# Two-layer network: selective state-space scan, attention, and routed expert feed-forward layers

A Trainium2 kernel in raw Bass, and a series of changes to it. Each change is traced through the code, then its result is given.

The kernel keeps 2048 tokens of width 128 in `x_tok` and runs `stage1`, a gated state-space scan with a routed expert layer, and then `stage3`, an attention layer with its own experts. `stage1` works in four chunks of 512 tokens: `prolog` prepares a chunk, 32 scan items per chunk pass through `partA` to `partE`, and `epilog`, `gates` and `ffn` finish it. `prolog`, `epilog`, `gates` and `ffn` are Python generators that the loop over `k` resumes between the scan items, so the three kinds of work are interleaved on the engines. Each engine has a `Lane` whose `do` instructions add 1 to its semaphore, and the returned marks become the waits of later instructions. Dictionaries such as `P` and lists such as `f6` and `b7` carry the marks that guard reused buffers and PSUM banks.

## The inputs

The reference program's inputs, by name, type and shape:

~~~text
L0_attn_x: float32 [1, 2048, 128]
L0_attn_in_proj_w: float32 [128, 512]
L0_attn_conv_w: float32 [256, 1, 4]
L0_attn_conv_b: float32 [256]
L0_attn_x_proj_w: float32 [256, 33]
L0_attn_dt_w: float32 [1, 256]
L0_attn_dt_b: float32 [256]
L0_attn_A_log: float32 [256, 16]
L0_attn_D_param: float32 [256]
L0_attn_out_proj_w: float32 [256, 128]
L0_ffn_shared_w1: float32 [512, 128]
L0_ffn_shared_w2: float32 [128, 512]
L0_ffn_experts_w1: float32 [8, 512, 128]
L0_ffn_experts_w2: float32 [8, 128, 512]
L0_ffn_gate_w: float32 [8, 128]
L1_attn_Wq_w: float32 [128, 128]
L1_attn_Wq_b: float32 [128]
L1_attn_Wk_w: float32 [128, 128]
L1_attn_Wk_b: float32 [128]
L1_attn_Wv_w: float32 [128, 128]
L1_attn_Wv_b: float32 [128]
L1_attn_convq_w: float32 [128, 128, 3]
L1_attn_convq_b: float32 [128]
L1_attn_convk_w: float32 [128, 128, 3]
L1_attn_convk_b: float32 [128]
L1_attn_qproj_w: float32 [128, 256]
L1_attn_qproj_b: float32 [128]
L1_attn_kproj_w: float32 [128, 256]
L1_attn_kproj_b: float32 [128]
L1_attn_tau1_w: float32 [256, 1, 3]
L1_attn_tau1_b: float32 [256]
L1_attn_tau2_w: float32 [16, 256, 1]
L1_attn_tau2_b: float32 [16]
L1_attn_del1_w: float32 [256, 1, 3]
L1_attn_del1_b: float32 [256]
L1_attn_del2_w: float32 [16, 256, 1]
L1_attn_del2_b: float32 [16]
L1_attn_out_w: float32 [128, 128]
L1_attn_out_b: float32 [128]
L1_ffn_W1: float32 [8, 128, 512]
L1_ffn_b1: float32 [8, 512]
L1_ffn_W2: float32 [8, 512, 128]
L1_ffn_b2: float32 [8, 128]
~~~

## The kernel

This version passes the check below. Parts that the changes do not touch are left out, as marked.

~~~python
from contextlib import ExitStack
import concourse.bass as bass
import numpy as np
from concourse import mybir
ALU = mybir.AluOpType
ACT = mybir.ActivationFunctionType
AX = mybir.AxisListType
F32 = mybir.dt.float32
BF16 = mybir.dt.bfloat16
T = 2048
NB = T // 128
NE = 8
NH = 16
TQ = 1024
E20 = float(np.float32(np.exp(20.0)))
LOG1P = [0.9999999992732804, -0.49999981737027194, 0.3333256943206084, -0.24987395019953507,
         0.1989154870228832, -0.16108664975266748, 0.12425163151193669, -0.08253601410389311,
         0.04155808633524785, -0.013445002542276745, 0.002037716592261226]
class Lane:
    def __init__(self, name, sem):
        self.name, self.sem, self.count, self.seen, self.items = name, sem, 0, {}, []
    def wait(self, *marks):
        for m in marks:
            if m is None:
                continue
            if isinstance(m, list):
                self.wait(*m)
                continue
            sem, value = m
            if self.seen.get(sem.name, 0) < value:
                self.seen[sem.name] = value
                self.items.append(lambda e, s=sem, v=value: e.wait_ge(s, v))
    def do(self, fn, *marks):
        self.wait(*marks)
        self.count += 1
        self.items.append(lambda e, s=self.sem: fn(e).then_inc(s, 1))
        return (self.sem, self.count)
    def quiet(self, fn, *marks):
        self.wait(*marks)
        self.items.append(lambda e: fn(e))
    def play(self, e):
        for item in self.items:
            item(e)
def iter_chain(*gens):
    for g in gens:
        yield from g
class Loads:
    def __init__(self, sem):
        self.sem, self.count = sem, 0
    def start(self, lane, out, in_, *marks):
        lane.wait(*marks)
        self.count += 16
        lane.items.append(lambda e: e.dma_start(out, in_).then_inc(self.sem, 16))
    def mark(self):
        return (self.sem, self.count)
def build(nc, A, out):
    with ExitStack() as ctx:
        def sem(name):
            return ctx.enter_context(nc.semaphore(name))
        pe, act, dve, pool, sp = (Lane(n, sem("s_" + n)) for n in ("pe", "act", "dve", "pool", "sp"))
        lanes = (pe, act, dve, pool, sp)
        used = [0]
        def sb(name, shape, dt=F32, stack=ctx):
            return stack.enter_context(nc.sbuf_tensor(name, shape, dt))
        def loads(name):
            return Loads(sem(name))
        def scratch(name, shape, dt):
            return nc.dram_tensor(name, shape, dt, kind="Internal").ap()
        PS = ctx.enter_context(nc.psum_tensor("PS", [128, 8, 512], F32))
        def bank(i, n=1):
            return PS[:, i, :] if n == 1 else PS[:, i:i + n, :].rearrange("p a b -> p (a b)")
        def meet():
            marks = [(x.sem, x.count) for x in lanes if x.count]
            for x in lanes:
                x.wait(*marks)
        x_tok = sb("x_tok", [128, NB, 128])
        xnT = sb("xnT", [128, T + 2])
        XN = xnT[:, 1:T + 1]
        ident = sb("ident", [128, 128])
        identb = sb("identb", [128, 128], BF16)
        cst = sb("cst", [128, 4])
        st6 = sb("st6", [128, NB, 6])
        mv = sb("mv", [128, NB, 2])
        rstd = sb("rstd", [128, NB])
        mhalf = sb("mhalf", [128, NB])
        d_x = loads("d_x")
        d_a = loads("d_a")
        d_f = loads("d_f")
        xv = A["L0_attn_x"].rearrange("o (b p) d -> p (o b) d", p=128)
        d_x.start(sp, x_tok[:, :, :], xv)
        c0 = pool.do(lambda e: e.memset(ident[:, :], 0.0))
        c1 = pool.do(lambda e: e.affine_select(out=ident[:, :], in_=ident[:, :], compare_op=ALU.not_equal, fill=1.0,
                                               base=0, pattern=[[-1, 128]], channel_multiplier=1), c0)
        c2 = pool.do(lambda e: e.memset(mhalf[:, :], -0.5))
        c3 = dve.do(lambda e: e.memset(xnT[:, 0:1], 0.0))
        c4 = dve.do(lambda e: e.memset(xnT[:, T + 1:T + 2], 0.0))
        c_const = [c1, c2, c3, c4]
        def mm(o, l, r, start, stop, *marks, sig=False):
            f = pe.do if sig else pe.quiet
            return f(lambda e: e.matmul(o, l, r, start=start, stop=stop), *marks)
        W = {nm: sb("w_" + nm + "1", [128, 128]) for nm in ("Wq", "Wk", "Wv", "out")}
        W.update({nm: sb("w_" + nm, [128, 3, 128]) for nm in ("convq", "convk")})
        W.update({nm: sb("w_" + nm, [128, 2, 128]) for nm in ("qproj", "kproj")})
        cols = sb("cols", [128, 8])
        t1w = sb("t1w", [128, 2, 2, 4])
        t2w = sb("t2w", [128, 2, 128])
        d2w = sb("d2w", [128, 2, 16])
        bb = sb("bb", [128, 2, 128])
        d_w = loads("d_w")
        def load_weights():
            for nm in ("Wq", "Wk", "Wv", "out"):
                d_w.start(sp, W[nm][:, :], A[f"L1_attn_{nm}_w"])
            for nm in ("convq", "convk"):
                d_w.start(sp, W[nm][:, :, :], A[f"L1_attn_{nm}_w"])
            for nm in ("qproj", "kproj"):
                d_w.start(sp, W[nm][:, :, :], A[f"L1_attn_{nm}_w"].rearrange("(g p) n -> p g n", p=128))
            d_w.start(sp, cols[:, :], A["cols"])
            d_w.start(sp, t1w[:, :, :, :], A["t1w"])
            d_w.start(sp, t2w[:, :, :], A["L1_attn_tau2_w"].rearrange("(p g) n -> p g n", g=2))
            d_w.start(sp, d2w[:, :, :], A["L1_attn_del2_w"].rearrange("(p g) n -> p g n", g=2))
            d_w.start(sp, bb[:, 0, :], A["L1_attn_Wv_b"].partition_broadcast(128))
            d_w.start(sp, bb[:, 1, :], A["L1_attn_out_b"].partition_broadcast(128))
        def stage1(ph):
            def sa(name, shape, dt=F32):
                return sb(name, shape, dt, ph)
            sel = sa("sel", [96, 32, 128], BF16)
            w_in = sa("w_in", [128, 512])
            w_cv = sa("w_cv", [128, 2, 4])
            w_cb = sa("w_cb", [128, 2])
            w_xp = sa("w_xp", [128, 2, 33])
            w_dt = sa("w_dt", [33, 256])
# ... lines 132 to 138 left out
            f_g = sa("f_g", [128, 8])
            hl = sa("hl", [128, 32])
            C = 512
            NA, NR, NW, NP = 6, 3, 5, 4
            xn1 = sa("xn1", [128, 4, 128])
            xin = sa("xin", [128, 2, C + 3])
            cv = sa("cv", [128, 2, C])
            row = sa("row", [33, C])
            s16 = sa("s16", [32, C], BF16)
            sr1 = sa("sr1", [32, C])
            vv = sa("vv", [128, C])
            pp_, yy = cv[:, 0, :], cv[:, 1, :]
            U = [sa(f"U{i}", [128, 2, C]) for i in range(3)]
            ZS = [sa(f"ZS{i}", [128, 2, C]) for i in range(2)]
            DL = [sa(f"DL{i}", [128, 2, C]) for i in range(2)]
            DU = [sa(f"DU{i}", [128, 2, C]) for i in range(2)]
            S3 = [sa(f"S3{i}", [96, C], BF16) for i in range(2)]
            ab = [sa(f"ab{i}", [128, C])[:, :] for i in range(NA)]
            rb = [sa(f"rb{i}", [128, C])[:, :] for i in range(NR)]
            wb = [sa(f"wb{i}", [128, C])[:, :] for i in range(NW)]
            pb = [sa(f"pb{i}", [128, C])[:, :] for i in range(NP)]
            Bb = [sa(f"Bb{i}", [128, C])[:, :] for i in range(3)]
            Cb = [sa(f"Cb{i}", [128, C])[:, :] for i in range(3)]
            TH = [sa(f"TH{i}", [128, C])[:, :] for i in range(4)]
            HB = [sa(f"HB{i}", [128, C])[:, :] for i in range(8)]
# ... lines 164 to 168 left out
            G = sa("G", [128, 4, 8])
            mx = sa("mx", [128, 4, 4])
            d_a.start(sp, w_in[:, :], A["L0_attn_in_proj_w"])
            d_a.start(sp, w_cv[:, :, :], A["L0_attn_conv_w"].rearrange("(g p) o k -> p g (o k)", p=128))
            d_a.start(sp, w_cb[:, :], A["L0_attn_conv_b"])
            d_a.start(sp, w_xp[:, :, :], A["L0_attn_x_proj_w"].rearrange("(g p) n -> p g n", p=128))
            d_a.start(sp, w_dt[32:33, :], A["L0_attn_dt_w"])
            d_a.start(sp, w_db[:, :], A["L0_attn_dt_b"])
            d_a.start(sp, w_al[:, :, :], A["L0_attn_A_log"].rearrange("(g p) n -> p g n", p=128))
            d_a.start(sp, w_D[:, :], A["L0_attn_D_param"])
            d_a.start(sp, w_out[:, :, :], A["L0_attn_out_proj_w"].rearrange("(g p) n -> p g n", p=128))
            d_f.start(sp, f_g[:, :], A["L0_ffn_gate_w"])
            d_f.start(sp, f_w1[:, 0, :], A["L0_ffn_shared_w1"])
            d_f.start(sp, f_w1[:, 1:9, :], A["L0_ffn_experts_w1"].rearrange("e d h -> d e h"))
            d_f.start(sp, f_w2[:, 0, :, :], A["L0_ffn_shared_w2"].rearrange("(k p) d -> p k d", p=128))
            for x in range(8):
                d_f.start(sp, f_w2[:, 1 + x, :, :], A["L0_ffn_experts_w2"][x].rearrange("(k p) d -> p k d", p=128))
            wa, wf = d_a.mark(), d_f.mark()
            load_weights()
            z0 = dve.do(lambda e: e.memset(xin[:, :, 0:3], 0.0))
            mA = act.do(lambda e: e.activation(Am[:, :], w_al[:, :, :].rearrange("p g n -> p (g n)"), ACT.Exp), wa)
            mA = act.do(lambda e: e.mul(Am[:, :], Am[:, :], -1.0), mA)
            b7 = [None]
            P = {}
            def norm(tc, xn, st, mark, bk, bfree_, free_xn):
                b0 = 4 * tc
                for b in range(4):
                    m = dve.do(lambda e, b=b: e.bn_stats(st6[:, st + b, :], x_tok[:, b0 + b, :]), mark)
                yield
                for b in range(4):
                    m2 = dve.do(lambda e, b=b: e.bn_aggr(mv[:, st + b, :], st6[:, st + b, :]), m)
                m = dve.do(lambda e: e.tensor_scalar(rstd[:, st:st + 4], mv[:, st:st + 4, 1], 1e-5, None, ALU.add), m2)
                m = pool.do(lambda e: e.tensor_tensor(rstd[:, st:st + 4], rstd[:, st:st + 4], mhalf[:, 0:4], ALU.pow),
                            m, c2)
                yield
                yield
                for b in range(4):
                    n = dve.do(lambda e, b=b: e.tensor_scalar(xn[:, b, :], x_tok[:, b0 + b, :],
                                                              mv[:, st + b, 0:1], rstd[:, st + b:st + b + 1],
                                                              ALU.subtract, ALU.mult), m, free_xn)
                yield
                for b in range(4):
                    t = pe.do(lambda e, b=b: e.transpose(bank(bk)[:, b * 128:(b + 1) * 128], xn[:, b, :],
                                                         ident[:, :]), n, bfree_[0], c1)
                m = act.do(lambda e: e.activation(XN[:, 512 * tc:512 * tc + 512], bank(bk), ACT.Copy), t)
                bfree_[0] = m
                yield
                return m, t
            pm = dict(s16=None, cv=None, xin=None, row=None, vv=None, yy=None, pp=None, sr=None, xn=None)
            def prolog(tc):
                ts = slice(512 * tc, 512 * tc + 512)
                Ux, Zx, Dx, Vx, Sx = U[tc % 3], ZS[tc % 2], DL[tc % 2], DU[tc % 2], S3[tc % 2]
                ln, pm["xn"] = yield from norm(tc, xn1, 4 * (tc % 2), d_x.mark(), 7, b7, pm["xn"])
                if tc:
                    for g in range(2):
                        z = dve.do(lambda e, g=g: e.tensor_copy(xin[:, g, 0:3], xin[:, g, C:C + 3]), pm["cv"])
                else:
                    z = z0
                mc = []
                for g in range(2):
                    t = mm(bank(7), w_in[:, 128 * g:128 * g + 128], XN[:, ts], True, True, wa, ln, b7[0], sig=True)
                    b7[0] = act.do(lambda e, g=g: e.activation(xin[:, g, 3:3 + C], bank(7), ACT.Copy), t, pm["cv"], z)
                    yield
                    m = dve.do(lambda e, g=g: e.tensor_scalar(cv[:, g, :], xin[:, g, 0:C], w_cv[:, g, 0:1],
                                                              w_cb[:, g:g + 1], ALU.mult, ALU.add),
                               b7[0], z, pm["silu"] if tc else None, pm["pp"])
                    for j in range(1, 4):
                        yield
                        m = dve.do(lambda e, g=g, j=j: e.scalar_tensor_tensor(
                            out=cv[:, g, :], in0=xin[:, g, j:j + C], scalar=w_cv[:, g, j:j + 1], in1=cv[:, g, :],
                            op0=ALU.mult, op1=ALU.add), m)
                    mc.append(m)
                pm["cv"] = m
                yield
                mu = []
                for g in range(2):
                    mu.append(act.do(lambda e, g=g: e.activation(Ux[:, g, :], cv[:, g, :], ACT.Silu), mc[g],
                                     P.get(("u", tc - 3))))
                pm["silu"] = mu[-1]
                mz = []
                for g in range(2):
                    t = mm(bank(7), w_in[:, 256 + 128 * g:384 + 128 * g], XN[:, ts], True, True, b7[0], sig=True)
                    b7[0] = act.do(lambda e, g=g: e.activation(Zx[:, g, :], bank(7), ACT.Silu), t,
                                   P.get(("z", tc - 2)))
                P["in", tc] = t
                P["mz", tc] = b7[0]
                yield
                for g in range(2):
                    t = mm(bank(7)[0:33, :], w_xp[:, g, :], Ux[:, g, :], g == 0, g == 1, mu[g], b7[0], sig=(g == 1))
                mr = act.do(lambda e: e.activation(row[0:33, :], bank(7)[0:33, :], ACT.Copy), t, pm["row"])
                b7[0] = mr
                yield
                sp3 = [Sx[32 * k:32 * k + 32, :] for k in range(3)]
                m = dve.do(lambda e: e.tensor_copy(sp3[0], row[0:32, :]), mr, P.get(("s", tc - 2)))
                m = dve.do(lambda e: e.tensor_tensor(sr1[:, :], row[0:32, :], sp3[0], ALU.subtract), m)
                yield
                m = dve.do(lambda e: e.tensor_copy(s16[:, :], sr1[:, :]), m, pm["s16"])
                mp = pm["s16"] = act.do(lambda e: e.activation(sp3[1], s16[:, :], ACT.Copy), m, P.get(("s", tc - 2)))
                m = dve.do(lambda e: e.tensor_tensor(sr1[:, :], sr1[:, :], s16[:, :], ALU.subtract), m)
                yield
                m3 = dve.do(lambda e: e.tensor_copy(sp3[2], sr1[:, :]), m)
                P["s3", tc] = [m3, mp]
                P["dl", tc], P["du", tc] = [], []
                for g in range(2):
                    t = mm(bank(7), w_dt[32:33, 128 * g:128 * g + 128], row[32:33, :], True, True, mr, b7[0], sig=True)
                    v1 = act.do(lambda e, g=g: e.activation(vv[:, :], bank(7), ACT.Identity, bias=w_db[:, g:g + 1]),
                                t, pm["vv"])
                    v2 = act.do(lambda e, g=g: e.activation(yy, bank(7), ACT.Abs, bias=w_db[:, g:g + 1]), t,
                                pm["yy"], mu)
                    b7[0] = v2
                    v2 = act.do(lambda e: e.activation(yy, yy, ACT.Exp, scale=-1.0), v2)
                    yield
                    m = dve.do(lambda e: e.tensor_scalar(pp_, yy, LOG1P[-1], None, ALU.mult), v2, pm["pp"], mu)
                    for c in LOG1P[-2::-1]:
                        m = dve.do(lambda e, c=c: e.scalar_tensor_tensor(out=pp_, in0=pp_, scalar=c,
                                                                         in1=yy, op0=ALU.add, op1=ALU.mult), m)
                        yield
                    pm["yy"] = m
                    m = dve.do(lambda e, g=g: e.scalar_tensor_tensor(out=Dx[:, g, :], in0=vv[:, :], scalar=0.0,
                                                                     in1=pp_, op0=ALU.max, op1=ALU.add), m, v1,
                               P.get(("dlr", tc - 2)))
                    pm["vv"] = pm["pp"] = m
                    P["dl", tc].append(m)
                    P["du", tc].append(pool.do(lambda e, g=g: e.tensor_tensor(Vx[:, g, :], Dx[:, g, :], Ux[:, g, :],
                                                                              ALU.mult), m, mu[g],
                                               P.get(("dur", tc - 2))))
                    yield
                pm["row"] = [t, m3]
            def spread_row(dst, k, rhs, marks, row_):
                t = mm(bank(2 + k), sel[:, row_, :], rhs, True, True, bc23[k], c_sel, *marks, sig=True)
                return t
            bc23 = [None, None]
            fa, fr_, fw, fp, fB, fC = [None] * NA, [None] * NR, [None] * NW, [None] * NP, [None] * 3, [None] * 3
            NS = 128
            Mx = {}
            hm = {}
            yev = [None, None]
            def at_(k):
                tc, r = divmod(k, 32)
                return tc, r // 2, r % 2
            def partA(k):
                tc, n, g = at_(k)
# ... lines 311 to 320 left out
                Mx["a", k] = act.do(lambda e: e.activation(ab[k % NA], DL[tc % 2][:, g, :], ACT.Exp,
                                                           scale=Am[:, c:c + 1]), mA, P["dl", tc][g], fa[k % NA])
                P["dlr", tc] = Mx["a", k]
            def partB(k):
                tc, n, g = at_(k)
                i = (k // 2) % 3
                a, r = ab[k % NA], rb[k % NR]
                m = dve.do(lambda e: e.tensor_scalar(a, a, 1.0, 1e-8, ALU.min, ALU.max), Mx["a", k])
                Mx["a", k] = m
                Mx["r", k] = act.do(lambda e: e.mul(r[:, 0:C:32], a[:, 0:C:32], E20), m, fr_[k % NR], rz)
                Mx["w", k] = pool.do(lambda e: e.tensor_tensor(wb[k % NW], DU[tc % 2][:, g, :], Bb[i], ALU.mult),
                                     Mx["B", k], fw[k % NW], P["du", tc][g])
                fB[i] = Mx["w", k]
                P["dur", tc] = Mx["w", k]
            def scanP(k):
                a, r, p = ab[k % NA], rb[k % NR], pb[k % NP]
                Mx["p", k] = dve.do(lambda e: e.tensor_tensor_scan(out=p, data0=a, data1=r, initial=0.0, op0=ALU.mult,
                                                                   op1=ALU.max), Mx["a", k], Mx["r", k], fp[k % NP])
                fr_[k % NR] = Mx["p", k]
            def mulW(k):
                w, p = wb[k % NW], pb[k % NP]
                Mx["w", k] = dve.do(lambda e: e.scalar_tensor_tensor(out=w, in0=p, scalar=1.0, in1=w, op0=ALU.min,
                                                                     op1=ALU.mult), Mx["p", k], Mx["w", k])
            def scanX(k):
                tc, n, g = at_(k)
                a, w, p = ab[k % NA], wb[k % NW], pb[k % NP]
                c = 16 * g + n
                init = 0.0 if tc == 0 else hl[:, c:c + 1]
                m = dve.do(lambda e: e.tensor_tensor_scan(out=p, data0=a, data1=w, initial=init, op0=ALU.mult,
                                                          op1=ALU.add), Mx["w", k], hm.get(c))
                fa[k % NA] = m
                Mx["x", k] = m
            def partD(k):
                tc, n, g = at_(k)
                i = (k // 2) % 3
                w, p = wb[k % NW], pb[k % NP]
                c = 16 * g + n
                m = pool.do(lambda e: e.tensor_tensor(w, p, Cb[i], ALU.mult), Mx["x", k], Mx["C", k])
                fC[i] = m
                fp[k % NP] = m
                if tc < 3:
                    hm[c] = pool.do(lambda e: e.tensor_copy(hl[:, c:c + 1], p[:, C - 1:C]), Mx["x", k])
                    fp[k % NP] = hm[c]
                Mx["c", k] = m
            def partE(k):
                tc, n, g = at_(k)
                t = mm(bank(g), ident[:, :], wb[k % NW], n == 0, n == 15, Mx["c", k], yev[g], sig=True)
                fw[k % NW] = t
                if n == 15:
                    Ux = U[tc % 3]
                    m = dve.do(lambda e: e.scalar_tensor_tensor(out=Ux[:, g, :], in0=Ux[:, g, :],
                                                                scalar=w_D[:, g:g + 1], in1=bank(g),
                                                                op0=ALU.mult, op1=ALU.add), t, P["du", tc][g])
                    yev[g] = m
                    P["y", tc, g] = m
            def epilog(tc):
                Ux, Zx = U[tc % 3], ZS[tc % 2]
                for g in range(2):
                    m = dve.do(lambda e, g=g: e.tensor_tensor(Ux[:, g, :], Ux[:, g, :], Zx[:, g, :], ALU.mult),
                               P["y", tc, g], P["mz", tc])
                P["z", tc] = m
                yield
                for j in range(4):
                    tb = slice(128 * j, 128 * j + 128)
                    for g in range(2):
                        t = mm(bank(6)[:, 128 * j:128 * j + 128], Ux[:, g, tb], w_out[:, g, :], g == 0, g == 1,
                               m, f6[0], sig=True)
                P["u", tc] = t
                yield
                xs = x_tok[:, 4 * tc:4 * tc + 4, :].rearrange("p b d -> p (b d)")
                m = dve.do(lambda e: e.tensor_tensor(xs, xs, bank(6), ALU.add), t)
                f6[0] = m
                yield
                ln, em["xn"] = yield from norm(tc, xn2, 8 + 4 * (tc % 2), [m, P["in", tc]], 6, f6, em["xn"])
                em["ln"] = ln
                for b in range(4):
                    t = mm(bank(6)[:, 8 * b:8 * b + 8], XN[:, 512 * tc + 128 * b:512 * tc + 128 * b + 128], f_g[:, :],
                           True, True, wf, ln, sig=True)
                yield
                f6[0] = dve.do(lambda e: e.tensor_copy(lg[:, :, :].rearrange("p b x -> p (b x)"), bank(6)[:, 0:32]), t)
                yield
            def gates(tc):
                m = f6[0]
                def bc(v):
                    return v.unsqueeze(2).to_broadcast([128, 4, 8])
                def first_max(src, mv_, onehot, m):
                    m = dve.do(lambda e: e.tensor_reduce(mv_, src, AX.X, ALU.max), m)
                    m = dve.do(lambda e: e.tensor_tensor(tmp[:, :, :], src, bc(mv_), ALU.is_equal), m)
                    yield
                    m = dve.do(lambda e: e.tensor_tensor(tmp[:, :, :], tmp[:, :, :], rank[:, :, :], ALU.mult), m, rk)
                    m = dve.do(lambda e: e.tensor_reduce(mx[:, 2, :], tmp[:, :, :], AX.X, ALU.max), m)
                    yield
                    return dve.do(lambda e: e.tensor_tensor(onehot, tmp[:, :, :], bc(mx[:, 2, :]), ALU.is_equal), m)
                m = yield from first_max(lg[:, :, :], mx[:, 0, :], oh[:, :, :], m)
                m = dve.do(lambda e: e.scalar_tensor_tensor(out=lg[:, :, :], in0=oh[:, :, :], scalar=-3.0e38,
                                                            in1=lg[:, :, :], op0=ALU.mult, op1=ALU.add), m)
                m = yield from first_max(lg[:, :, :], mx[:, 1, :], G[:, :, :], [m, em["G"]] if em["G"] else m)
                m = dve.do(lambda e: e.tensor_tensor(mx[:, 2, :], mx[:, 1, :], mx[:, 0, :], ALU.subtract), m)
                yield
                m = act.do(lambda e: e.activation(mx[:, 2, :], mx[:, 2, :], ACT.Exp), m)
                yield
                m = dve.do(lambda e: e.tensor_scalar(mx[:, 3, :], mx[:, 2, :], 2.0, 2.0, ALU.mult, ALU.add), m)
                m = dve.do(lambda e: e.reciprocal(mx[:, 3, :], mx[:, 3, :]), m)
                m = dve.do(lambda e: e.tensor_tensor(mx[:, 2, :], mx[:, 2, :], mx[:, 3, :], ALU.mult), m)
                yield
                m = dve.do(lambda e: e.tensor_tensor(oh[:, :, :], oh[:, :, :], bc(mx[:, 3, :]), ALU.mult), m)
                m = dve.do(lambda e: e.tensor_tensor(G[:, :, :], G[:, :, :], bc(mx[:, 2, :]), ALU.mult), m)
                m = dve.do(lambda e: e.tensor_tensor(G[:, :, :], G[:, :, :], oh[:, :, :], ALU.add), m)
                yield
                em["gate"] = m
                yield
            def both(a, b):
                while next(a, 0) is None:
                    yield
                    next(b)
                    yield
                yield from b
            f6 = [None]
            fu = [None, None]
            fh, ft = [None] * 8, [None] * 4
            em = dict(xn=None, G=None)
            def ffn(tc):
                ts = slice(512 * tc, 512 * tc + 512)
                i = 36 * tc
                for e_ in range(9):
                    for j in range(4):
                        k, tk, hk = i % 2, i % 4, i % 8
                        t = mm(bank(4 + k), f_w1[:, e_, 128 * j:128 * j + 128], XN[:, ts], True, True, fu[k], wf,
                               em["ln"], sig=True)
                        m = act.do(lambda e, k=k, tk=tk: e.activation(TH[tk], bank(4 + k), ACT.Tanh, scale=0.5), t,
                                   ft[tk])
                        pend.append((hk, e_, j, tk, k, m))
                        i += 1
                        if len(pend) > 1:
# ... lines 455 to 464 left out
            def hide():
                hk, e_, j, tk, k, m = pend.pop(0)
                m = dve.do(lambda e: e.scalar_tensor_tensor(out=HB[hk], in0=TH[tk], scalar=1.0, in1=bank(4 + k),
                                                            op0=ALU.add, op1=ALU.mult), m, fh[hk])
                fu[k] = ft[tk] = m
                ready.append((hk, e_, j, m))
            def down(tc, n):
                if n == 0 and tail:
                    e_, t = tail.pop(0)
                    for b in range(4):
                        xs = x_tok[:, 4 * tc + b, :]
                        f6[0] = xm[b] = dve.do(lambda e, b=b, xs=xs: e.scalar_tensor_tensor(
                            out=xs, in0=bank(6)[:, 128 * b:128 * b + 128],
                            scalar=G[:, b, e_ - 1:e_] if e_ else 0.5, in1=xs, op0=ALU.mult, op1=ALU.add),
                            t, em["gate"], xm[b])
                for _ in range(n):
                    b = nb[0]
                    nb[0] = (b + 1) % 4
                    for i, (hk, e_, j, m) in enumerate(ready[:4]):
                        t = mm(bank(6)[:, 128 * b:128 * b + 128], HB[hk][:, 128 * b:128 * b + 128], f_w2[:, e_, j, :],
                               i == 0, i == 3, m, f6[0], wf, sig=(i == 3))
                    if b == 3:
                        for hk, *_ in ready[:4]:
                            fh[hk] = t
                        del ready[:4]
                        tail.append((e_, t))
            tail = []
            nb = [0]
            xm = [None] * 4
            def drain(gen):
                for _ in gen:
                    pass
            def pull(gen):
                if gen is not None:
                    next(gen, None)
            def SCH(r):
                return 3 if 2 <= r < 8 else 1 + r % 2
            first = prolog(0)
            next(first)
            next(first)
            s0 = pool.do(lambda e: e.memset(sel[:, :, :], 0.0))
            for k in range(3):
                s0 = pool.do(lambda e, k=k: e.affine_select(
                    out=sel[:, :, :], in_=sel[:, :, :], compare_op=ALU.not_equal, fill=1.0,
                    base=-32 * k, pattern=[[-1, 32], [0, 128]], channel_multiplier=1), s0)
            c_sel = s0
            rz = None
            for i in range(NR):
                rz = pool.do(lambda e, i=i: e.memset(rb[i], 0.0))
            rk = None
            for x in range(8):
                rk = pool.do(lambda e, x=x: e.memset(rank[:, :, x], 8.0 - x))
            drain(first)
            sgen = None
            pgen = None
            owed = 0
            for k in range(-3, NS + 2):
                if k >= 0 and k % 32 == 0 and k // 32 < 3:
                    pgen = prolog(k // 32 + 1)
                if k % 32 == 2 and k > 32:
                    if sgen is not None:
                        drain(sgen)
                    tc = k // 32 - 1
                    sgen = iter_chain(epilog(tc), both(gates(tc), ffn(tc)))
                if k + 3 < NS:
                    partA(k + 3)
                if 0 <= k < NS:
                    mulW(k)
                pull(pgen)
                n = SCH(k % 32)
                if 0 <= k + 2 < NS:
                    partB(k + 2)
# ... lines 537 to 548 left out
                if 0 <= k - 2 < NS:
                    partE(k - 2)
                if k % 32 == 27 and pgen is not None:
                    drain(pgen)
                    pgen = None
            if sgen is not None:
                drain(sgen)
            def later():
                for tc in range(3):
                    _, pm["xn"] = yield from norm(tc, xn1, 4 * (tc % 2), P["x", tc], 7, b7, pm["xn"])
            lgen = later()
            for _ in iter_chain(epilog(3), both(gates(3), ffn(3))):
# ... lines 561 to 563 left out
        def stage3(ph):
            def sa(name, shape, dt=F32):
                return sb(name, shape, dt, ph)
            ww = d_w.mark()
            tauR = sa("tauR", [128, T])
            va = sa("va", [128, NB, NH, 32])
            QZ = sa("QZ", [128, 2, NH, 512], BF16)
            tmpl = sa("tmpl", [128, NH])
            KS = sa("KS", [128, 8, T], BF16)
# ... lines 573 to 594 left out
            TC = [aa[:, 2048 * i:2048 * i + 2048] for i in range(4)]
            PD = [aa[:, 8192 + 2056 * i:8192 + 2056 * i + T + 2] for i in range(2)]
# ... lines 597 to 657 left out
            def conv(wn, cn, pn, i):
                nonlocal bk
                for q in range(4):
                    k = 2 + bk % 4
                    bk += 1
                    for j in range(3):
                        t = mm(bank(k), W[cn][:, j, :], PD[i][:, 512 * q + j:512 * q + j + 512], j == 0, j == 2,
                               free[k], ev_[i, q], ev_[i, min(q + 1, 3)], zp[-1], sig=(j == 2))
                    free[k] = ev2[i, q] = act.do(lambda e, k=k, q=q, i=i: e.activation(
                        C3[i][:, 512 * q:512 * q + 512], bank(k), ACT.Identity, bias=cols[:, 2 + i:3 + i]), t, mxn)
            def proj(wn, cn, pn, i):
                nonlocal bk
                for q in range(4):
                    k = 2 + bk % 4
                    bk += 1
                    mm(bank(k), W[pn][:, 0, :], PD[i][:, 1 + 512 * q:513 + 512 * q], True, False, free[k])
                    t = mm(bank(k), W[pn][:, 1, :], C3[i][:, 512 * q:512 * q + 512], False, True, ev2[i, q], sig=True)
                    free[k] = ev3[i, q] = act.do(lambda e, k=k, q=q, i=i: e.activation(
                        C3[i][:, 512 * q:512 * q + 512], bank(k), ACT.Identity, bias=cols[:, 4 + i:5 + i]), t)
            gl, ms = {}, {}
            def gelu(i):
                for g in range(2):
                    gl[i, g] = act.do(lambda e, c=TC[2 * i + g]: e.activation(c, c, ACT.Gelu), mcv[i, g])
# ... lines 681 to 693 left out
            def parts_of(src, outs, *marks):
                m = dve.do(lambda e: e.tensor_copy(outs[0], src), *marks)
                m = dve.do(lambda e: e.tensor_tensor(src, src, outs[0], ALU.subtract), m)
                m = dve.do(lambda e: e.tensor_copy(outs[1], src), m)
                m = dve.do(lambda e: e.tensor_tensor(src, src, outs[1], ALU.subtract), m)
                return dve.do(lambda e: e.tensor_copy(outs[2], src), m)
# ... lines 700 to 703 left out
            def load_q(qc):
                sl = qc % 2
                qs = slice(512 * qc, 512 * qc + 512)
                for hh in range(2):
                    for gi, pk in enumerate(grp[0]):
                        srcd = sc[pk, :, qs].rearrange("(a b r) t -> b r a t", b=2, r=8)[hh]
                        d_q[sl].start(sp, QZ[64 * hh + 8 * gi:64 * hh + 8 * gi + 8, sl, hh:NH:2, :], srcd, mqs[qc], zb[sl],
                                      used[sl])
                    if qc >= 2:
                        d_q[sl].start(sp, QZ[64 * hh + 51:64 * hh + 54, sl, hh:NH:2, :], zrow[:, :].unsqueeze(1).to_broadcast([3, 8, 512]), zz, used[sl])
                qkm[qc] = d_q[sl].mark()
# ... lines 715 to 766 left out
            NG = 16
# ... lines 768 to 931 left out
                def count(dst, src, n, m):
                    m = dve.do(lambda e: e.tensor_tensor(c16[:, :, 0:n], src.unsqueeze(2).to_broadcast([128, 4, n]),
                                                         kk[:, :, 0:n], ALU.is_ge), m, cm)
                    return dve.do(lambda e: e.tensor_reduce(dst, c16[:, :, 0:n], AX.X, ALU.add), m)
# ... lines 936 to 968 left out
            def pull(gen, n=1):
                for _ in range(n):
                    if gen is not None and next(gen, 0) == 0:
                        return None
                return gen
            def drain(gen):
                for _ in gen:
                    pass
            def all_maxima():
                for G in range(NG):
                    if G % 4 == 2 and G < 14:
                        load_q(G // 4 + 1)
                    yield from maxima(G) if G else first_maxima()
            d_o = loads("d_o")
            ov = out.rearrange("o (b p) d -> p (o b) d", p=128)
            HB = [free0[:, 512 * x:512 * x + 512] for x in range(8)]
# ... lines 985 to 1031 left out
            for G in range(NG):
# ... lines 1033 to 1037 left out
                def pv(kb, pt, ms):
                    for j in range(4):
                        f = pe.do if j == 3 else pe.quiet
                        t = f(lambda e, j=j, kb=kb, pt=pt, hg=hg, G=G: e.matmul(
                            bank(6 + G % 2)[32 * j:32 * j + 32, :], va[:, kb, 4 * hg + j, :],
                            pt[:, 512 * j:512 * j + 512], start=(kb == 0), stop=(kb == NB - 1)),
                            ms, fO[G % 2] if kb == 0 else None, mva)
                    return t
                pend = None
                for kb in range(NB):
                    pt = Pt[kb % 3]
                    ms = []
                    for n in range(4):
# ... lines 1051 to 1057 left out
                        gen = pull(gen, 1 + (n == 3 and kb % 4 == 1))
                        if gen is None and n == 3:
                            xg = pull(xg or experts())
                        if n == 1 and pend is not None:
                            fP[(kb - 1) % 3] = pv(*pend)
                    pend = (kb, pt, ms)
                    if kb >= 1:
                        post = pull(post)
                fP[(NB - 1) % 3] = tl = pv(*pend)
                while post is not None and hg != 0:
                    post = pull(post)
                used[qc % 2] = tl
# ... lines 1070 to 1078 left out
        for n, stage in ((2, stage1), (4, stage3)):
            with ExitStack() as ph:
                stage(ph)
            if DEBUG == n:
                finish(ctx, nc, lanes, x_tok, out, loads, meet)
                return
        play(ctx, nc, lanes)
def play(ctx, nc, lanes):
    pe, act, dve, pool, sp = lanes
    block = ctx.enter_context(nc.Block())
    @block.tensor
    def _(e):
        pe.play(e)
    @block.scalar
    def _(e):
        act.play(e)
    @block.vector
    def _(e):
        dve.play(e)
    @block.gpsimd
    def _(e):
        pool.play(e)
    @block.sync
    def _(e):
        sp.play(e)
def finish(ctx, nc, lanes, x_tok, out, loads, meet):
    d_o = loads("d_o")
    meet()
    d_o.start(lanes[4], out.rearrange("o (b p) d -> p (o b) d", p=128), x_tok[:, :, :])
    lanes[4].wait(d_o.mark())
    play(ctx, nc, lanes)
DEBUG = 0
def kernel(**inputs):
    import numpy as _np
    import concourse.bacc as _bacc
    from concourse import mybir as _mybir
    from concourse.bass_utils import run_bass_kernel_spmd as _run
    a = {k: _np.asarray(v) for k, v in inputs.items()}
    lay = dict(a)
    for n in ("L0_attn_conv_b", "L0_attn_dt_b", "L0_attn_D_param"):
        lay[n] = a[n].reshape(2, 128).T
    lay["L0_ffn_shared_w1"] = a["L0_ffn_shared_w1"].T
    lay["L0_ffn_shared_w2"] = a["L0_ffn_shared_w2"].T
    lay["L0_ffn_experts_w1"] = a["L0_ffn_experts_w1"].transpose(0, 2, 1)
    lay["L0_ffn_experts_w2"] = a["L0_ffn_experts_w2"].transpose(0, 2, 1)
    lay["L0_ffn_gate_w"] = a["L0_ffn_gate_w"].T
    for n in ("Wq_w", "Wk_w", "Wv_w", "out_w", "qproj_w", "kproj_w"):
        lay["L1_attn_" + n] = a["L1_attn_" + n].T
    for n in ("convq_w", "convk_w"):
        lay["L1_attn_" + n] = a["L1_attn_" + n].transpose(1, 2, 0)
    rep = _np.repeat(a["L1_attn_tau2_b"], 8)
    lay["cols"] = _np.stack([lay.pop("L1_attn_" + n) for n in ("Wq_b", "Wk_b", "convq_b", "convk_b", "qproj_b",
                                                              "kproj_b")]
                            + [rep, _np.pad(lay.pop("L1_attn_del2_b"), (0, 112))], axis=1)
    lay.pop("L1_attn_tau2_b")
    lay["t1w"] = _np.stack([_np.concatenate([lay.pop(f"L1_attn_{n}_w").reshape(128, 2, 3),
                                             lay.pop(f"L1_attn_{n}_b").reshape(128, 2, 1)], axis=2)
                            for n in ("tau1", "del1")], axis=1)
    lay["L1_attn_tau2_w"] = _np.repeat(a["L1_attn_tau2_w"][:, :, 0], 8, axis=0).T
    lay["L1_attn_del2_w"] = a["L1_attn_del2_w"][:, :, 0].T
    lay["L1_ffn_b1"] = a["L1_ffn_b1"].reshape(8, 4, 128).transpose(2, 0, 1)
    nc = _bacc.Bacc("TRN2", target_bir_lowering=False, num_devices=1)
    arrays, aps = {}, {}
    for n, v in lay.items():
        v = _np.ascontiguousarray(v)
        arrays[f"in_{n}"] = v
        aps[n] = nc.dram_tensor(f"in_{n}", v.shape, _mybir.dt.from_np(v.dtype), kind="ExternalInput").ap()
    o = nc.dram_tensor("out_0", (1, 2048, 128), _mybir.dt.float32, kind="ExternalOutput").ap()
    build(nc, aps, o)
    r = _run(nc, [arrays], core_ids=[0])
    return r.results[0]["out_0"]
~~~

## The check

Each version is built for the chip and then run in the instruction-level simulator with its race detector on. The run must end, and the outputs must be finite and agree with the reference within bounds. A version can fail by a data race (a PSUM bank conflict among them), a semaphore race, a deadlock, NaN or inf, wrong values, a read of memory that it has not written, or a refusal by the build. The simulator fills memory that was never written with NaN and refuses most reads of bytes that still belong to an earlier tile.

## Change 1, to the kernel above

~~~diff
--- before.py
+++ after.py
@@ -498,7 +498,7 @@
                 if gen is not None:
                     next(gen, None)
             def SCH(r):
-                return 3 if 2 <= r < 8 else 1 + r % 2
+                return 3 if 3 <= r < 10 else 1 + r % 2
             first = prolog(0)
             next(first)
             next(first)
@@ -521,7 +521,7 @@
             for k in range(-3, NS + 2):
                 if k >= 0 and k % 32 == 0 and k // 32 < 3:
                     pgen = prolog(k // 32 + 1)
-                if k % 32 == 2 and k > 32:
+                if k % 32 == 3 and k > 32:
                     if sgen is not None:
                         drain(sgen)
                     tc = k // 32 - 1
~~~

The `epilog`, `gates` and `ffn` generator of chunks 0 to 2 starts one step later, and the three-pull window in `SCH` moves to steps 3 through 9. Two things are to be checked: whether `epilog` records `P["z", tc]` and `P["u", tc]` before the `prolog` that looks them up with `P.get`, and whether `drain(sgen)` still finishes one chunk before the next `epilog` uses `bank(6)`.

The new test holds at `k` = 35, 67 and 99, while `prolog(2)` and `prolog(3)` are created at `k` = 32 and 64. In `prolog`, `norm` yields five times, the convolution loops eight times, and one more `yield` follows, so the `P.get` lookups of `"u"` and `"z"` lie in the fifteenth resumption. Two `pull(pgen)` calls a step put that at step 39 for chunk 2; even three resumptions a step would put it at step 36. `epilog(0)` sets `P["z", 0]` before its first `yield` and `P["u", 0]` before its second, and `SCH` gives 3 for step 35. `P["z", 0]` is in place, `P["z", 1]` follows the same count 32 steps later, and only `prolog(3)` wants `P["u", 0]`.

At steps 67 and 99 `drain(sgen)` runs the old chain to its end before a new `epilog` is created, and the `drain(sgen)` after the loop precedes `epilog(3)`. The new `w_out` matmuls then wait on `f6[0]`, which `down` sets from its VectorE reads of `bank(6)`.

Verdict: it passes the check.

Result: the version passed the check.

## Change 2, on top of change 1

~~~diff
--- before.py
+++ after.py
@@ -387,6 +387,8 @@
                                m, f6[0], sig=True)
                 P["u", tc] = t
                 yield
+                yield
+                yield
                 xs = x_tok[:, 4 * tc:4 * tc + 4, :].rearrange("p b d -> p (b d)")
                 m = dve.do(lambda e: e.tensor_tensor(xs, xs, bank(6), ALU.add), t)
                 f6[0] = m
@@ -521,7 +523,7 @@
             for k in range(-3, NS + 2):
                 if k >= 0 and k % 32 == 0 and k // 32 < 3:
                     pgen = prolog(k // 32 + 1)
-                if k % 32 == 3 and k > 32:
+                if k % 32 == 2 and k > 32:
                     if sgen is not None:
                         drain(sgen)
                     tc = k // 32 - 1
~~~

The `sgen` start returns to step 2, and `epilog` yields twice more between the `w_out` matmuls and the addition into `x_tok`. Two things are to be checked: whether `bank(6)` is left untouched by other work from those matmuls until the addition reads it, and whether `partE` has set `P["y", tc, g]` for both halves when `epilog` first runs.

`epilog` issues the `w_out` matmuls in its second resumption and the addition in its fifth. In between, for chunks 0 to 2, the loop issues scan work and `prolog`: `partE` writes `bank(g)`, which is bank 0 or 1, `partA` writes `bank(2)` and `bank(3)`, and `prolog` writes `bank(7)`; `later`, which is made beside `epilog(3)`, gives its `norm` bank 7. `norm`, the router matmul and `down` use `bank(6)` after the addition in the same chain, and the previous chain is drained before this one is created. The addition waits on `t`, the last matmul's mark, and matmuls complete in program order, as the Trainium skill's TensorE page states. `bank(6)` reaches the addition intact.

For chunk 0 the start test holds at `k` = 34. `partE(k - 2)` handles item 30 in step 32 and item 31 in step 33; both have `n == 15`, with `g` 0 and 1. `P["y", 0, 0]` and `P["y", 0, 1]` therefore exist before the generator does. The added yields follow `P["z", tc]` and `P["u", tc]`, so these are still recorded in the first and second resumptions, of a chain created one step sooner.

Verdict: it passes the check.

Result: the version passed the check.

## Change 3, to the kernel above

~~~diff
--- before.py
+++ after.py
@@ -185,6 +185,8 @@
                 d_f.start(sp, f_w2[:, 1 + x, :, :], A["L0_ffn_experts_w2"][x].rearrange("(k p) d -> p k d", p=128))
             wa, wf = d_a.mark(), d_f.mark()
             load_weights()
+            for w in (w_cv[:, :, :].rearrange("p g k -> p (g k)"), w_cb[:, :]):
+                mw = dve.do(lambda e, w=w: e.tensor_scalar(w, w, 0.5, None, ALU.mult), wa)
             z0 = dve.do(lambda e: e.memset(xin[:, :, 0:3], 0.0))
             mA = act.do(lambda e: e.activation(Am[:, :], w_al[:, :, :].rearrange("p g n -> p (g n)"), ACT.Exp), wa)
             mA = act.do(lambda e: e.mul(Am[:, :], Am[:, :], -1.0), mA)
@@ -231,7 +233,7 @@
                     yield
                     m = dve.do(lambda e, g=g: e.tensor_scalar(cv[:, g, :], xin[:, g, 0:C], w_cv[:, g, 0:1],
                                                               w_cb[:, g:g + 1], ALU.mult, ALU.add),
-                               b7[0], z, pm["silu"] if tc else None, pm["pp"])
+                               b7[0], z, mw, pm["silu"] if tc else None, pm["pp"])
                     for j in range(1, 4):
                         yield
                         m = dve.do(lambda e, g=g, j=j: e.scalar_tensor_tensor(
@@ -242,14 +244,19 @@
                 yield
                 mu = []
                 for g in range(2):
-                    mu.append(act.do(lambda e, g=g: e.activation(Ux[:, g, :], cv[:, g, :], ACT.Silu), mc[g],
-                                     P.get(("u", tc - 3))))
+                    m = act.do(lambda e, g=g: e.activation(Ux[:, g, :], cv[:, g, :], ACT.Tanh), mc[g],
+                               P.get(("u", tc - 3)))
+                    yield
+                    mu.append(dve.do(lambda e, g=g: e.scalar_tensor_tensor(
+                        out=Ux[:, g, :], in0=Ux[:, g, :], scalar=1.0, in1=cv[:, g, :], op0=ALU.add, op1=ALU.mult), m))
                 pm["silu"] = mu[-1]
-                mz = []
                 for g in range(2):
                     t = mm(bank(7), w_in[:, 256 + 128 * g:384 + 128 * g], XN[:, ts], True, True, b7[0], sig=True)
-                    b7[0] = act.do(lambda e, g=g: e.activation(Zx[:, g, :], bank(7), ACT.Silu), t,
-                                   P.get(("z", tc - 2)))
+                    m = act.do(lambda e, g=g: e.activation(Zx[:, g, :], bank(7), ACT.Tanh, scale=0.5), t,
+                               P.get(("z", tc - 2)))
+                    yield
+                    b7[0] = dve.do(lambda e, g=g: e.scalar_tensor_tensor(
+                        out=Zx[:, g, :], in0=Zx[:, g, :], scalar=1.0, in1=bank(7), op0=ALU.add, op1=ALU.mult), m)
                 P["in", tc] = t
                 P["mz", tc] = b7[0]
                 yield
~~~

Both `ACT.Silu` calls in `prolog` become `ACT.Tanh` followed by a VectorE multiply, and `w_cv` and `w_cb` are halved beforehand. Two things are to be checked: whether `Ux` and `Zx` both hold their values at the scale that their later readers expect, and whether `bank(7)` and `cv` keep their contents until the new VectorE multiplies have read them.

`w_cv` and `w_cb` are multiplied by 0.5, and the first tap waits on `mw`, so `cv` holds h/2, where h is the convolution output. `Ux` becomes (tanh(h/2) + 1) · h/2, which is silu(h), the value that its readers had before. For `Zx`, `scale=0.5` halves only the argument of the `ACT.Tanh`; the VectorE multiply takes `bank(7)` itself, which holds z. The result is (tanh(z/2) + 1) · z = 2 · silu(z). At z = 2 that is about 3.52, where silu gives about 1.76.

`epilog` multiplies `Ux` by `Zx` with a plain `ALU.mult`, so the gated product is doubled, and so is the projection through `w_out` in `bank(6)`. The residual `xs` in the following addition is not doubled, so the `norm` after it cannot cancel the factor.

The buffers themselves are kept: `b7[0]` is now the VectorE mark that the next `bank(7)` matmul awaits, and writes to `yy` and `pp_`, the views of `cv`, wait on `mu`. The wrong scale stays in `x_tok` and reaches the output.

Verdict: it gives wrong values.

Result: the version gave wrong values.

~~~text
output 0 (1, 2048, 128): relative error 9.179e-01 (under 2e-2 is asked for); farthest at (0, 487, 61): 8.166040420532227 for -1.0673952102661133
~~~
